# A change to a kernel

A Trainium2 kernel in raw Bass. Each change is traced through the code before it is run; then its result is given, and at the end why.

## The inputs

The reference program's inputs, by name, type and shape:

~~~text
L0_attn_input_states: float32 [2, 512, 512]
L0_attn_in_proj_w: float32 [18560, 512]
L0_attn_conv_w: float32 [10240, 1, 4]
L0_attn_conv_b: float32 [10240]
L0_attn_dt_bias: float32 [128]
L0_attn_A_log: float32 [128]
L0_attn_D: float32 [128]
L0_attn_norm_w: float32 [8192]
L0_attn_out_w: float32 [512, 8192]
L0_ffn_w1: float32 [1376, 512]
L0_ffn_w3: float32 [1376, 512]
L0_ffn_w2: float32 [512, 1376]
L0_ffn_lora_A1: float32 [16, 512]
L0_ffn_lora_B1: float32 [1376, 16]
L0_ffn_lora_A3: float32 [16, 512]
L0_ffn_lora_B3: float32 [1376, 16]
L0_ffn_lora_A2: float32 [16, 1376]
L0_ffn_lora_B2: float32 [512, 16]
~~~

## The kernel

This version passes the check below. Parts that the changes do not touch are left out, as marked.

~~~python
from contextlib import ExitStack
import concourse.bass as bass
from concourse import mybir
F32 = mybir.dt.float32
F32R = mybir.dt.float32r
ALU = mybir.AluOpType
ACT = mybir.ActivationFunctionType
P = 128
BATCH, SEQ, HID = 2, 512, 512
TOK = BATCH * SEQ
KT = HID // P
HEADS, HDIM, GROUPS = 128, 64, 8
GH = HEADS // GROUPS
GCH = GH * HDIM
CT = GCH // P
INTER = HEADS * HDIM
CHUNKS = TOK // P
SEQ_CHUNKS = SEQ // P
TILES = CT + 2
# ... lines 20 to 22 left out
FFN = 1376
FT = -(-FFN // P)
FLAST = FFN - (FT - 1) * P
RANK = 16
LORA_SCALE = 32.0 / 16.0
EPS = 1e-5
QUARTERS = 4
QH = GH // QUARTERS
RING = 2
PIECE = KT * P
GATE_PIECES = KT * GCH // PIECE
WPIECES = GATE_PIECES + CT
QV = 2
# ... lines 36 to 41 stand in the diff
LN_AT, ECUM_AT, TURN_COLS_AT, COLS_AT, FIRST_GAPS_AT = 1, (5, 7), (8, 10, 12, 14), (9, 11, 13, 15), 16
DT_AT, GAPS_TILE, SCORES_TILE = (1, 2), 7, 8
W_AT = [1 + w for w in range(GATE_PIECES)] + [1 + GATE_PIECES + w * 3 // 2 for w in range(CT)]
STACK = 3 * 2 * RANK
LA_COLS = KT * STACK + 2
NPAR = TILES * TAPS + TILES + CT
# ... lines 48 to 67 left out
def rows_of(m):
    return P if m < FT - 1 else FLAST
def build(nc, x_in, wx_in, w_in, wdt_in, par_in, dt_bias_in, a_log_in, d_in,
          w1_in, w3_in, w2_in, la_in, lb_in, l2_in, out):
    rows_dram = nc.dram_tensor("cum_scratch", (CHUNKS, HEADS, P), F32, kind="Internal").ap()
    cols_dram = nc.dram_tensor("cols_scratch", (GROUPS, P, 4 * CHUNKS * GH), F32, kind="Internal").ap()
    cdec_dram = nc.dram_tensor("cdec_scratch", (HEADS, CHUNKS), F32, kind="Internal").ap()
    with ExitStack() as ctx:
        def sb(name, shape, dt=F32):
            return ctx.enter_context(nc.sbuf_tensor(name, shape, dt))
        def sem(name):
            return ctx.enter_context(nc.semaphore(name))
        x_h, x_l = sb("x_h", [P, KT, TOK], F32R), sb("x_l", [P, KT, TOK], F32R)
# ... lines 81 to 84 left out
        raw = sb("raw", [P, 2 * RING, PIECE])
        raw_x, raw_w = raw[:, 0:RING, :], raw[:, RING:2 * RING, :]
        par = sb("par", [P, NPAR])
        acc = sb("acc", [P, CHUNKS, HID])
        ident = sb("ident", [P, P])
        causal = sb("causal", [P, P])
        minus_half = sb("minus_half", [P, 1])
        one = sb("one", [P, 1])
        cdecT = sb("cdecT", [P, CHUNKS])
        eps = sb("eps", [P, 1])
        stats = sb("stats", [P, CHUNKS, 6])
        moments = sb("moments", [P, CHUNKS, 2])
        inv_std = sb("inv_std", [P, CHUNKS])
# ... lines 98 to 100 left out
        x_ch = sb("x_ch", [P, CT, TOK])
# ... lines 102 to 106 left out
        decay = sb("decay", [P, GH, P])
        skip = sb("skip", [P, 2, GCH])
# ... lines 109 to 114 left out
        state = sb("state", [P, GCH])
# ... lines 116 to 121 stand in the diff
        w_raw = ([raw_w[:, n, :] for n in range(RING)] + [t[:, h * 512:(h + 1) * 512] for t in (xw, state) for h in range(2)]
                 + [skip[:, a, h * 512:(h + 1) * 512] for a in range(2) for h in range(2)]
# ... lines 124 to 130 stand in the diff
        sigz = y
        dtT, elastT, ecumT, ncumT = [x_ch[:, k, :] for k in range(4, 8)]
        colsT = [t[:, seq(b)] for t in (xw, state) for b in range(BATCH)]
        fw_h, fw_l = [w[:, :, :].rearrange("p k (a n) -> p (k a) n", a=2) for w in (wg_h, wg_l)]
        hid_h, hid_l = [w[:, :, :].rearrange("p (s a) n -> p s (a n)", a=2) for w in (ow_h, ow_l)]
        hidden = [x_ch[:, m, :] for m in range(CT)] + [skip[:, 0, :], skip[:, 1, :], y[:, :]]
# ... lines 137 to 141 left out
        lb_raw = lora[0:STACK, LA_COLS:LA_COLS + FFN]
        la_h, la_l = fw_h[:, FSPLIT - 1, 0:KT * STACK], fw_l[:, FSPLIT - 1, 0:KT * STACK]
        lb = [t[0:STACK, k, 0:rows_of(m)] for m, (t, k) in enumerate([(gT_h, k) for k in range(CT)]
                                                                      + [(gT_l, k) for k in range(FT - CT)])]
        low = [w[0:STACK, :, :].rearrange("p s n -> p (s n)") for w in (wx_h, wx_l)]
        a2 = [(skip[0:RANK, 1, :], y[0:RANK, :])[m // CT][:, (m % CT) * P:(m % CT) * P + rows_of(m)] for m in range(FT)]
        b2T = state[0:RANK, 512:1024]
# ... lines 149 to 164 stand in the diff
        cum0_loaded = sem("cum0_loaded")
        f_loaded = [sem(f"f_loaded{i}") for i in range(FRAW)]
        w2_loaded = [sem(f"w2_loaded{i}") for i in range(FT)]
# ... lines 168 to 170 left out
        const_ready = sem("const_ready")
# ... lines 172 to 178 stand in the diff
        x_h_ready = sem("x_h_ready")
        x_l_ready = sem("x_l_ready")
# ... lines 181 to 186 left out
        wx_l_ready = sem("wx_l_ready")
        w_h_ready = sem("w_h_ready")
        w_l_ready = sem("w_l_ready")
# ... lines 190 to 207 left out
        y_psum = sem("y_psum")
# ... lines 209 to 223 left out
        gT_l_ready = sem("gT_l_ready")
        o_psum = sem("o_psum")
        acc_ready = sem("acc_ready")
        la_h_ready = sem("la_h_ready")
        la_l_ready = sem("la_l_ready")
        lb_scaled = sem("lb_scaled")
        lb_h_ready = sem("lb_h_ready")
        lb_l_ready = sem("lb_l_ready")
        low_psum = sem("low_psum")
        low_h_ready = sem("low_h_ready")
        low_l_ready = sem("low_l_ready")
        b2_scaled = sem("b2_scaled")
        lora_psum = sem("lora_psum")
        merged = sem("merged")
        fw_h_ready = sem("fw_h_ready")
        fw_l_ready = sem("fw_l_ready")
# ... lines 240 to 243 left out
        hidden_ready = sem("hidden_ready")
# ... lines 245 to 253 left out
            return sum(1 for q in range(c) if q % SEQ_CHUNKS > 0)
# ... lines 255 to 262 stand in the diff
            return ap.rearrange("p (h d) -> p h d", h=ap.shape[1] // HDIM)
        def spread(ap, n):
            return ap.unsqueeze(2).broadcast_to([ap.shape[0], ap.shape[1], n])
# ... lines 266 to 274 left out
        def _(sp):
# ... lines 276 to 281 left out
            def load_cols(g):
                sp.dma_start(cols[:, :, :, :].rearrange("p k c h -> p (k c h)"), cols_dram[g]).then_inc(cols_loaded, 16)
                rows = cdec_dram.rearrange("(g h) c -> g (h c)", g=GROUPS)[g]
                sp.dma_start(cdec[:, :, :].rearrange("p h c -> p (h c)"),
                             rows.unsqueeze(0).broadcast_to([P, GH * CHUNKS])).then_inc(cols_loaded, 16)
                sp.dma_start(d_row[:, :], d_in[g].unsqueeze(0).broadcast_to([P, GH])).then_inc(cols_loaded, 16)
            def load_cum0(g):
                sp.dma_start(cum0[:, :], cols_dram[g, :, 0:GH]).then_inc(cum0_loaded, 16)
            def store_rows(b):
# ... lines 291 to 300 stand in the diff
                if c == 1:
# ... lines 302 to 315 left out
            def stream(g, t):
                if t + RING < TILES:
                    sp.wait_ge(wx_l_ready, g * TILES + t + 2)
                    load_wx(g, t + RING)
# ... lines 320 to 325 stand in the diff
                    for t in range(RING):
                        load_wx(following, t)
                    sp.wait_ge(w_l_ready, g * WPIECES + WPIECES)
                    for w in range(RING):
                        load_w(following, w)
# ... lines 331 to 342 stand in the diff
                    sp.wait_ge(g_ready, g * CHUNKS + CHUNKS)
                    for w in range(RING + 2, RING + 8):
                        load_w(following, w)
                    load_cols(following)
                    sp.wait_ge(sq_ready, g * CHUNKS + CHUNKS)
                    for w in range(RING + 8, RING + 10):
                        load_w(following, w)
                    sp.wait_ge(gT_psum, g * (2 * CHUNKS) + 2 * CHUNKS)
                    for w in range(RING + 10, WIDLE):
                        load_w(following, w)
            for t in range(TILES):
                stream(0, t)
                if t == 4:
# ... lines 356 to 359 left out
                    sp.dma_start(cdec_dram, cdecT[:, :]).then_inc(cdec_stored, 16)
# ... lines 361 to 367 stand in the diff
                        n = k * BATCH + b
                        sp.wait_ge(cols_out, n + 1)
                        dst = cols_dram.rearrange("g p (k b n) -> p g k b n", k=4, b=BATCH)[:, :, k, b, :]
                        sp.dma_start(dst, colsT[n % 4].rearrange("p (g n) -> p g n", g=GROUPS)).then_inc(cols_stored[n % 4], 16)
# ... lines 372 to 375 left out
            with sp.Fori(0, GROUPS - 1) as g:
                scan(g, g + 1)
                for t in range(TILES):
                    stream(g + 1, t)
# ... lines 380 to 393 stand in the diff
            sp.dma_start(b2T, l2_in[:, 0:HID]).then_inc(lora2_loaded, 16)
            sp.dma_start(skip[0:RANK, 1, :], l2_in[:, HID:HID + GCH]).then_inc(lora2_loaded, 16)
            sp.dma_start(y[0:RANK, 0:FFN - GCH], l2_in[:, HID + GCH:HID + FFN]).then_inc(lora2_loaded, 16)
            for m in range(FT):
                sp.dma_start(w2_raw[m][0:rows_of(m), :], w2_in[0:rows_of(m), m, :]).then_inc(w2_loaded[m], 16)
            for p in range(FRAW, 2 * FT):
                sp.wait_ge(fw_l_ready, p - FRAW + 1)
# ... lines 401 to 407 left out
        def _(pool):
# ... lines 409 to 411 left out
            pool.memset(minus_half[:, :], -0.5).then_inc(pool_step, 1)
            pool.memset(eps[:, :], EPS).then_inc(pool_step, 1)
            pool.wait_ge(pool_step, 5)
            pool.affine_select(out=ident[:, :], in_=ident[:, :], compare_op=ALU.not_equal, fill=1.0, base=0,
# ... lines 416 to 421 stand in the diff
                pool.tensor_tensor(wx_l[:, s, :], raw_x[:, s, :], wx_h[:, s, :].bitcast(F32),
                                   ALU.subtract).then_inc(wx_l_ready, 1)
            def w_low(g, w):
                pool.wait_ge(w_h_ready, g * WPIECES + w + 1)
                if w >= GATE_PIECES:
                    n = NORM0 + w - GATE_PIECES
                    pool.tensor_tensor(w_raw[w], w_raw[w], par[:, n:n + 1].broadcast_to([P, PIECE]),
                                       ALU.mult).then_inc(ow_scaled, 1)
                    pool.wait_ge(ow_scaled, g * CT + w - GATE_PIECES + 1)
                dst, src = w_part(w, wg_l, ow_l), w_part(w, wg_h, ow_h)
                pool.tensor_tensor(dst, w_raw[w], src.bitcast(F32), ALU.subtract).then_inc(w_l_ready, 1)
            def skip_of(g, c):
# ... lines 434 to 440 stand in the diff
                pool.wait_ge(par_loaded, g * 16 + 16)
                for n in range(HALVES):
                    if n % BATCH == 1 and n // BATCH + RING < TILES:
                        wx_low(g, n // BATCH + RING)
                    if n in W_AT:
                        w_low(g, W_AT.index(n))
            def scan(g, last):
                pool.wait_ge(cols_loaded, g * 48 + 48)
                skip_of(g, 0)
                for c in range(CHUNKS):
                    if c + 1 < CHUNKS:
                        skip_of(g, c + 1)
                    pool.wait_ge(sq_ready, g * CHUNKS + c + 1)
                    if c >= 2:
                        pool.wait_ge(acc_ready, g * CHUNKS + c - 1)
                    pool.tensor_tensor(mean_sq[:, c % 2:c % 2 + 1], ssq[:, c % 2:c % 2 + 1], eps[:, :],
                                       ALU.add).then_inc(mean_ready, 1)
# ... lines 458 to 463 stand in the diff
            with pool.Fori(0, GROUPS - 1) as g:
# ... lines 465 to 484 stand in the diff
                pool.tensor_tensor(fw_l[0:r, s, :], w2_raw[m][0:r, :], fw_h[0:r, s, :].bitcast(F32),
# ... lines 486 to 497 stand in the diff
                if t < 0:
                    act.wait_ge(wx_loaded[s], 16)
                elif s == wx_slot(-1):
                    act.wait_ge(wx_loaded[s], g * (16 * TILES // RING) + 16 * ((t + 1) // RING) + 16)
                else:
                    act.wait_ge(wx_loaded[s], g * (16 * TILES // RING) + 16 * (t // RING) + 16)
                if t >= RING:
                    act.wait_ge(proj_ready, g * HALVES + BATCH * (t - RING + 1))
                act.activation(wx_h[:, s, :], raw_x[:, s, :], ACT.Copy).then_inc(wx_h_ready, 1)
            def w_high(g, w):
                act.wait_ge(w_loaded[w], g * 16 + 16)
                if w < GATE_PIECES:
                    last = act.activation(w_part(w, wg_h, ow_h), w_raw[w], ACT.Copy)
                else:
# ... lines 512 to 521 stand in the diff
            wx_high(0, 0)
            act.wait_ge(small_loaded, 32)
            for b in range(BATCH):
                act.wait_ge(dt_psum, b + 1)
                act.activation(absz[:, seq(b)], dt_bank[b][:, :], ACT.Abs, bias=dt_bias[:, :]).then_inc(act_head, 1)
# ... lines 527 to 533 left out
            def head(n):
# ... lines 535 to 547 left out
                if n in COLS_AT:
# ... lines 549 to 551 left out
                    for b in range(BATCH):
# ... lines 553 to 556 left out
                        src = xt[b][:, :].rearrange("p (c g h) -> p g c h", c=SEQ_CHUNKS, g=GROUPS)
# ... lines 558 to 564 left out
            def tap_of(g, n):
# ... lines 566 to 569 left out
                act.activation(conv[:, n % 4, :], conv_bank[n % 4][:, :], ACT.Identity,
                               bias=par[:, CONV_B0 + t:CONV_B0 + t + 1],
# ... lines 572 to 577 left out
            def copy_x(g, c):
# ... lines 579 to 581 left out
                for h in range(2):
                    last = act.activation(skip[:, c % 2, half(h)], xt[h][:, :], ACT.Copy)
                last.then_inc(x_copied, 1)
            def copy_b(g, c):
                act.wait_ge(cb_psum, g * CHUNKS + c + 1)
# ... lines 587 to 596 stand in the diff
            def exp_of(g, c):
                for q in range(QUARTERS):
                    act.wait_ge(gap_act, (g * CHUNKS + c) * QUARTERS + q + 1)
                    act.wait_ge(gap_dve, (g * CHUNKS + c) * QUARTERS + q + 1)
                    d = decay[:, q * QH:(q + 1) * QH, :]
# ... lines 602 to 635 left out
            def scan(g, last):
                for c in range(CHUNKS):
                    if c + 1 < CHUNKS:
                        copy_x(g, c + 1)
                        copy_b(g, c + 1)
                    act.wait_ge(g_ready, g * CHUNKS + c + 1)
                    if c >= 2:
                        act.wait_ge(mean_ready, g * CHUNKS + c - 1)
                    act.activation(sg[:, :], y[:, :], ACT.Square, scale=GCH ** -0.5,
                                   accum_out=ssq[:, c % 2:c % 2 + 1]).then_inc(sq_ready, 1)
                    gT_high(g, c)
                    if not last and c >= CHUNKS - RING:
                        wx_high(g, TILES + c - CHUNKS + RING)
                    if c + 1 < CHUNKS or not last:
                        gaps_of(g, c + 1)
# ... lines 651 to 656 stand in the diff
                convolve(g + 1)
            scan(GROUPS - 1, True)
            act.wait_ge(lora_loaded, 32)
            act.wait_ge(gate_psum, GROUPS * CHUNKS)
            act.activation(la_h, la_raw, ACT.Copy).then_inc(la_h_ready, 1)
            act.activation(lb_raw, lb_raw, ACT.Copy, scale=LORA_SCALE).then_inc(lb_scaled, 1)
            def fw_high(p):
                n = KT * rows_of(p // 2)
                act.wait_ge(f_loaded[p % FRAW], 16 * (p // FRAW) + 16)
                if p == FSPLIT - 1:
                    act.wait_ge(low_psum, 2 * BATCH - 2)
                if p >= FSPLIT:
                    act.wait_ge(h_psum, (p - FSPLIT) // 2 * BATCH + BATCH)
                act.activation(fw_h[:, p % FSPLIT, 0:n], raw[:, p % FRAW, 0:n], ACT.Copy).then_inc(fw_h_ready, 1)
            def hid_high(m):
# ... lines 672 to 675 left out
                act.activation(hid_h[0:r, m % FHID, :], hidden[m][0:r, :], ACT.Copy).then_inc(hid_h_ready, 1)
            def w2_high(m):
                r, p = rows_of(m), 2 * FT + m
                if m < FSPLIT:
                    act.wait_ge(h_psum, (p - FSPLIT) // 2 * BATCH + BATCH)
                else:
# ... lines 682 to 706 stand in the diff
                    act.wait_ge(h_psum, n + 1)
                    if n >= 2:
                        act.wait_ge(hidden_ready, n - 1)
                    act.activation(silu1[0:r, b, :], proj[b][0:r, :], ACT.Silu).then_inc(h_silu, 1)
                if m + 2 < FT:
                    fw_high(2 * m + 4)
# ... lines 713 to 715 left out
                if m >= FT - 2:
                    w2_high(m - FT + 2)
            for m in range(FT):
                if m >= 2:
                    w2_high(m)
                if m >= FHID:
# ... lines 722 to 751 stand in the diff
                ins.then_inc(dve_head, 1)
# ... lines 753 to 789 left out
            def prepare_x(g, c):
                dve.wait_ge(xt_ready, g * CHUNKS + c + 1)
                for h in range(2):
                    last = dve.tensor_tensor(per_head(xdt[:, c % 2, half(h)]), per_head(xt[h][:, :]),
                                             spread(cols[:, DT, c, h * 8:h * 8 + 8], HDIM), ALU.mult)
                last.then_inc(xdt_ready, 1)
            def prepare_xw(g, c):
# ... lines 797 to 801 left out
                last = dve.tensor_tensor(per_head(xw[:, :]), per_head(xdt[:, c % 2, :]),
                                         spread(cols[:, ELAST, c, :], HDIM), ALU.mult)
                last.then_inc(xw_ready, 1)
            def prepare_cb(g, c):
# ... lines 806 to 815 stand in the diff
                    last.then_inc(gap_dve, 1)
            def prepare_scores(g, c):
                dve.wait_ge(cb_ready, g * CHUNKS + c + 1)
                for q in range(QUARTERS):
                    dve.wait_ge(exp_ready, (g * CHUNKS + c) * QUARTERS + q + 1)
                    d = decay[:, q * QH:(q + 1) * QH, :]
                    dve.tensor_tensor(d, d, cb[:, c % 2, :].unsqueeze(1).broadcast_to([P, QH, P]),
                                      ALU.mult).then_inc(score_ready, 1)
            def scale_across(g, c):
# ... lines 825 to 827 left out
                for h in range(2):
                    last = dve.tensor_tensor(per_head(proj[h][:, :]), per_head(proj[h][:, :]),
# ... lines 830 to 841 stand in the diff
                fade_state(g, c)
                dve.wait_ge(y_sum, g * CHUNKS + c + 1)
                if c % SEQ_CHUNKS > 0:
                    dve.wait_ge(z_ready, g * NINTER + n_inter(c) + 1)
                    for h in range(2):
                        last = dve.tensor_tensor(y[:, half(h)], y[:, half(h)], proj[h][:, :], ALU.add)
# ... lines 848 to 858 left out
            def advance_state(g, c):
# ... lines 860 to 865 left out
                for h in range(2):
                    if fade:
                        last = dve.tensor_tensor(state[:, half(h)], state[:, half(h)], xt[h][:, :], ALU.add)
# ... lines 869 to 882 left out
            def convolve(g, scores_tile, beside=None):
# ... lines 884 to 904 left out
                dve.wait_ge(w_l_ready, g * WPIECES + WPIECES)
# ... lines 906 to 908 left out
            def scan(g, last):
                for c in range(CHUNKS):
# ... lines 911 to 916 stand in the diff
                    if c + 1 < CHUNKS or not last:
                        prepare_gaps(g, c + 1)
                    if c + 1 < CHUNKS:
# ... lines 920 to 942 stand in the diff
                dve.wait_ge(w2_loaded[m], 16)
                w = w2_raw[m][0:r, :]
                dve.tensor_tensor(w, w, (cbb, ob)[m % 2][0:r, :], ALU.add).then_inc(merged, 1)
            def hid_low(m):
                r = rows_of(m)
# ... lines 948 to 961 left out
            for c in range(CHUNKS):
                dve.wait_ge(f_psum, c + 1)
                dve.tensor_tensor(acc[:, c, :], bank[c][:, :], acc[:, c, :], ALU.add).then_inc(result_ready, 1)
        @block.tensor
        def _(pe):
            def split_product(dst, terms, more=False):
                for k, (wh, wl, xh, xl) in enumerate(terms):
                    pe.matmul(dst, wh, xh, start=(k == 0), stop=False)
# ... lines 970 to 995 stand in the diff
                k = TURN_COLS_AT.index(n)
# ... lines 997 to 1035 left out
            def inside(g, c):
# ... lines 1037 to 1041 left out
                for h in range(GH):
                    if h % QH == 0:
# ... lines 1044 to 1050 stand in the diff
                pe.wait_ge(state_ready, g * NSTATE + n_state(c))
                pe.wait_ge(sg_ready, g * CHUNKS + c + 1)
                for h in range(2):
                    last = pe.matmul(proj[h][:, :], bcT[:, 1, tok(c)], state[:, half(h)], start=True, stop=True)
                last.then_inc(z_psum, 1)
            def new_state(g, c):
# ... lines 1057 to 1061 left out
                for h in range(2):
                    last = pe.matmul(xt[h][:, :], b_tok[:, c % 2, :], xw[:, half(h)], start=True, stop=True)
                last.then_inc(st_psum, 1)
            def turn_g(g, c):
                pe.wait_ge(g_ready, g * CHUNKS + c + 1)
                for h in range(2):
# ... lines 1068 to 1078 stand in the diff
            def project_in(g, n):
                t, b = n // BATCH, n % BATCH
                if b == 0:
                    pe.wait_ge(wx_l_ready, g * TILES + t + 2)
# ... lines 1083 to 1085 left out
            def convolve(g, first, beside=None):
# ... lines 1087 to 1090 left out
                    if beside:
                        beside(n)
# ... lines 1093 to 1099 stand in the diff
                    if c + 1 < CHUNKS:
                        turn_x(g, c + 1)
                        match(g, c + 1)
                    if c > 0:
                        inside(g, c)
                        across(g, c)
                    if c == 0:
# ... lines 1107 to 1171 stand in the diff
    import numpy as np
# ... lines 1173 to 1204 left out
    lb = np.concatenate([a["ffn_lora_B1"].T, a["ffn_lora_B3"].T] * 3, axis=0)
# ... lines 1206 to 1229 left out
~~~

## The check

Each version is built for the chip and then run in the instruction-level simulator with its race detector on. The run must end, and the outputs must be finite and agree with the reference within bounds. A version can fail by a data race, a semaphore race, a deadlock, NaN or inf, wrong values, a read of memory that it has not written, or a refusal by the build. The simulator fills memory that was never written with NaN and refuses most reads of bytes that still belong to an earlier tile. The race detector takes semaphore waits and drains, with what follows from them, as order. Queue order serves between TensorE's matmuls and transposes, except in the row-tile case below; on another engine it does not order a compute instruction's write after an earlier compute instruction's read, whatever the distance. It also counts as data races, when nothing orders them, two engines on one PSUM bank and 32-partition quadrant, reads included; two matmuls from different row tiles of one tiling mode into one bank and quadrant; and two Pool instructions in which different Q7 cores both read or both write the same 16 partitions, the cores being counted from each operand's start partition. A wait on an engine's compute instruction covers its earlier compute instructions. Most reads of SBUF or PSUM bytes last written under another tensor's name are refused, padding included.

## Change 1, to the kernel above

~~~diff
--- before.py
+++ after.py
@@ -36,6 +36,7 @@
 FRAW = 4
 FSPLIT = 8
 FHID = 4
+FLATE = 3
 CB_AT, COPY_AT, SCORES_AT = 8, 11, 13
 SILU_LAG = 3
 EARLY = 2
@@ -116,6 +117,8 @@
         ssq = sb("ssq", [P, 2])
         mean_sq = sb("mean_sq", [P, 2])
         rstd = sb("rstd", [P, 2])
+        def tok(c):
+            return slice(c * P, (c + 1) * P)
         def seq(b):
             return slice(b * SEQ, (b + 1) * SEQ)
         conv = xdt[:, :, :].rearrange("p a (b n) -> p (a b) n", b=2)
@@ -124,7 +127,10 @@
                  + [t[:, h * 512:(h + 1) * 512] for t in (sg, y) for h in range(2)])
         WIDLE = len(w_raw)
         w_raw = w_raw + [raw_w[:, n, :] for n in range(WPIECES - WIDLE)]
-        xn = skip[:, 0, :].rearrange("p (a n) -> p a n", a=2)
+        def xn(k, c):
+            if k == 0:
+                return skip[:, 0, (c % 2) * HID:(c % 2 + 1) * HID].rearrange("p (k t) -> p k t", k=KT)
+            return x_ch[:, 0:KT, tok(c)]
         absz = lnp = decay[:, 0:8, :].rearrange("p h t -> p (h t)")
         expz = fix = decay[:, 8:16, :].rearrange("p h t -> p (h t)")
         onep = dA = sg
@@ -149,16 +155,17 @@
         bank = [ctx.enter_context(nc.psum_tensor(f"bank{i}", [P, 512], F32)) for i in range(8)]
         proj, xt, yb, cbb, ob = bank[0:2], bank[2:4], bank[4:6], bank[6], bank[7]
         conv_bank = proj + yb
-        ln_bank = xt + yb
         dt_bank = (cbb, ob)
-        low_bank = proj
+        low_bank = yb
+        def norm_bank(k, c):
+            return (xt + yb)[c % 4] if k == 0 else ob if c < CHUNKS - 2 else (cbb, yb[1])[c - CHUNKS + 2]
         x_loaded = [sem(f"x_loaded{i}") for i in range(CHUNKS)]
         small_loaded = sem("small_loaded")
         wx_loaded = [sem(f"wx_loaded{i}") for i in range(RING)]
         w_loaded = [sem(f"w_loaded{i}") for i in range(WPIECES)]
         par_loaded = sem("par_loaded")
         cols_loaded = sem("cols_loaded")
-        decay_loaded = sem("decay_loaded")
+        decay_loaded = [sem(f"decay_loaded{q}") for q in range(QUARTERS)]
         rows_stored = sem("rows_stored")
         cdec_stored = sem("cdec_stored")
         cols_stored = [sem(f"cols_stored{i}") for i in range(2 * BATCH)]
@@ -172,7 +179,7 @@
         pool_step = sem("pool_step")
         stats_ready = sem("stats_ready")
         moments_ready = sem("moments_ready")
-        std_ready = sem("std_ready")
+        var_ready = sem("var_ready")
         inv_ready = sem("inv_ready")
         xn_ready = sem("xn_ready")
         xnT_psum = sem("xnT_psum")
@@ -255,8 +262,6 @@
         def n_fade(c):
             return sum(1 for q in range(c) if 0 < q % SEQ_CHUNKS < SEQ_CHUNKS - 1)
         NSTATE, NINTER, NFADE = n_state(CHUNKS), n_inter(CHUNKS), n_fade(CHUNKS)
-        def tok(c):
-            return slice(c * P, (c + 1) * P)
         def half(h):
             return slice(h * 512, (h + 1) * 512)
         def per_head(ap):
@@ -291,10 +296,10 @@
                 cs = slice(b * SEQ_CHUNKS, (b + 1) * SEQ_CHUNKS)
                 sp.dma_start(rows_dram[cs].rearrange("c h t -> h c t"),
                              ncumT[:, seq(b)].rearrange("p (c t) -> p c t", c=SEQ_CHUNKS)).then_inc(rows_stored, 16)
-            def load_decay(g, c):
-                rows = rows_dram[c].rearrange("(g h) t -> g (h t)", g=GROUPS)[g]
-                sp.dma_start(decay[:, :, :].rearrange("p h t -> p (h t)"),
-                             rows.unsqueeze(0).broadcast_to([P, GH * P])).then_inc(decay_loaded, 16)
+            def load_decay(g, c, q):
+                rows = rows_dram[c].rearrange("(n h) t -> n (h t)", h=QH)[g * QUARTERS + q]
+                sp.dma_start(decay[:, q * QH:(q + 1) * QH, :].rearrange("p h t -> p (h t)"),
+                             rows.unsqueeze(0).broadcast_to([P, QH * P])).then_inc(decay_loaded[q], 16)
             x_t = x_in.rearrange("(c p) n -> c p n", p=P)
             for c in range(CHUNKS):
                 sp.dma_start(acc[:, c, :], x_t[c]).then_inc(x_loaded[c], 16)
@@ -320,6 +325,10 @@
                 if WIDLE + t < WPIECES:
                     sp.wait_ge(w_l_ready, g * WPIECES + t + 1)
                     load_w(g, WIDLE + t)
+            def load_f(p):
+                n = KT * rows_of(p // 2)
+                src = (w1_in, w3_in)[p % 2][:, (p // 2) * PIECE:(p // 2) * PIECE + n]
+                sp.dma_start(raw[:, p % FRAW, 0:n], src).then_inc(f_loaded[p % FRAW], 16)
             def scan(g, following):
                 if following is not None:
                     sp.wait_ge(wx_l_ready, g * TILES + TILES + 1)
@@ -331,12 +340,18 @@
                     sp.wait_ge(x_ready, g * HALVES + HALVES)
                     load_cum0(following)
                     load_par(following)
+                else:
+                    sp.wait_ge(wx_l_ready, GROUPS * TILES + 1)
+                    sp.wait_ge(w_l_ready, GROUPS * WPIECES)
+                    for p in range(FRAW):
+                        load_f(p)
                 for c in range(CHUNKS):
-                    sp.wait_ge(y_psum, g * CHUNKS + c + 1)
-                    if c + 1 < CHUNKS:
-                        load_decay(g, c + 1)
-                    elif following is not None:
-                        load_decay(following, 0)
+                    for q in range(QUARTERS):
+                        sp.wait_ge(y_psum, (g * CHUNKS + c) * QUARTERS + q + 1)
+                        if c + 1 < CHUNKS:
+                            load_decay(g, c + 1, q)
+                        elif following is not None:
+                            load_decay(following, 0, q)
                 if following is not None:
                     for w in range(RING, RING + 2):
                         load_w(following, w)
@@ -361,7 +376,8 @@
                     for w in range(RING + 8, WIDLE):
                         load_w(0, w)
                     sp.wait_ge(rows_stored, 16 * BATCH)
-                    load_decay(0, 0)
+                    for q in range(QUARTERS):
+                        load_decay(0, 0, q)
                 if t >= TILES - 4:
                     k = t - TILES + 4
                     for b in range(BATCH):
@@ -380,14 +396,6 @@
             scan(GROUPS - 1, None)
             sp.dma_start(lora[:, 0:LA_COLS], la_in).then_inc(lora_loaded, 16)
             sp.dma_start(lb_raw, lb_in).then_inc(lora_loaded, 16)
-            def load_f(p):
-                n = KT * rows_of(p // 2)
-                src = (w1_in, w3_in)[p % 2][:, (p // 2) * PIECE:(p // 2) * PIECE + n]
-                sp.dma_start(raw[:, p % FRAW, 0:n], src).then_inc(f_loaded[p % FRAW], 16)
-            sp.wait_ge(wx_l_ready, GROUPS * TILES + 1)
-            sp.wait_ge(w_l_ready, GROUPS * WPIECES)
-            for p in range(FRAW):
-                load_f(p)
             sp.wait_ge(g_ready, GROUPS * CHUNKS)
             sp.wait_ge(sq_ready, GROUPS * CHUNKS)
             sp.wait_ge(gT_psum, GROUPS * CHUNKS * 2)
@@ -416,6 +424,12 @@
                                pattern=[[-1, P]], channel_multiplier=1).then_inc(const_ready, 1)
             pool.affine_select(out=causal[:, :], in_=causal[:, :], compare_op=ALU.is_ge, fill=0.0, base=0,
                                pattern=[[1, P]], channel_multiplier=-1).then_inc(const_ready, 1)
+            def norm_inverse(k, c):
+                n = k * CHUNKS + c
+                pool.wait_ge(moments_ready, n + 1)
+                pool.tensor_tensor(inv_std[:, c:c + 1], moments[:, c, 1:2], eps[:, :], ALU.add).then_inc(var_ready, 1)
+                pool.wait_ge(var_ready, n + 1)
+                pool.tensor_tensor(inv_std[:, c:c + 1], inv_std[:, c:c + 1], minus_half[:, :], ALU.pow).then_inc(inv_ready, 1)
             def wx_low(g, t):
                 pool.wait_ge(wx_h_ready, g * TILES + t + 2)
                 s = wx_slot(t)
@@ -434,7 +448,10 @@
                 pool.wait_ge(x_copied, g * CHUNKS + c + 1)
                 s = per_head(skip[:, c % 2, :])
                 pool.tensor_tensor(s, s, spread(d_row[:, :], HDIM), ALU.mult).then_inc(skip_ready, 1)
-            wx_low(0, -1)
+            for c in range(CHUNKS):
+                norm_inverse(0, c)
+                if c == 5:
+                    wx_low(0, -1)
             wx_low(0, 0)
             wx_low(0, 1)
             def weights(g):
@@ -458,6 +475,8 @@
                     pool.wait_ge(mean_ready, g * CHUNKS + c + 1)
                     pool.tensor_tensor(rstd[:, c % 2:c % 2 + 1], mean_sq[:, c % 2:c % 2 + 1], minus_half[:, :],
                                        ALU.pow).then_inc(rstd_ready, 1)
+                    if last and c > 0:
+                        norm_inverse(1, c - 1)
                     if not last and c >= CHUNKS - RING:
                         wx_low(g, TILES + c - CHUNKS + RING)
             weights(0)
@@ -465,20 +484,25 @@
                 scan(g, False)
                 weights(g + 1)
             scan(GROUPS - 1, True)
+            norm_inverse(1, CHUNKS - 1)
             pool.wait_ge(la_h_ready, 1)
             pool.tensor_tensor(la_l, la_raw, la_h.bitcast(F32), ALU.subtract).then_inc(la_l_ready, 1)
-            pool.wait_ge(la_l_ready, 1)
+            def fw_low(p):
+                n = KT * rows_of(p // 2)
+                pool.wait_ge(fw_h_ready, p + 1)
+                pool.tensor_tensor(fw_l[:, p % FSPLIT, 0:n], raw[:, p % FRAW, 0:n], fw_h[:, p % FSPLIT, 0:n].bitcast(F32),
+                                   ALU.subtract).then_inc(fw_l_ready, 1)
+            for p in range(FRAW):
+                fw_low(p)
+            pool.wait_ge(fw_l_ready, FRAW)
             pool.wait_ge(lb_h_ready, FT)
             for m in range(FT):
                 mid = slice(2 * RANK, 4 * RANK)
                 pool.tensor_tensor(lb[m][mid, :], lb_raw[mid, m * P:m * P + rows_of(m)], lb[m][mid, :].bitcast(F32),
                                    ALU.subtract).then_inc(lb_l_ready, 1)
             pool.wait_ge(lb_l_ready, FT)
-            for p in range(2 * FT):
-                n = KT * rows_of(p // 2)
-                pool.wait_ge(fw_h_ready, p + 1)
-                pool.tensor_tensor(fw_l[:, p % FSPLIT, 0:n], raw[:, p % FRAW, 0:n], fw_h[:, p % FSPLIT, 0:n].bitcast(F32),
-                                   ALU.subtract).then_inc(fw_l_ready, 1)
+            for p in range(FRAW, 2 * FT):
+                fw_low(p)
             for m in range(FT):
                 r, s = rows_of(m), (2 * FT + m) % FSPLIT
                 pool.wait_ge(w2_h_ready, m + 1)
@@ -486,12 +510,9 @@
                                    ALU.subtract).then_inc(w2_l_ready, 1)
         @block.scalar
         def _(act):
-            def norm_root(k, c):
-                act.wait_ge(moments_ready, k * CHUNKS + c + 1)
-                act.activation(inv_std[:, c:c + 1], moments[:, c, 1:2], ACT.Sqrt, bias=EPS).then_inc(std_ready, 1)
             def norm_high(k, c):
                 act.wait_ge(xnT_psum, k * CHUNKS + c + 1)
-                act.activation(x_h[:, :, tok(c)], ln_bank[c % 4][:, :].rearrange("p (k t) -> p k t", k=KT),
+                act.activation(x_h[:, :, tok(c)], norm_bank(k, c)[:, :].rearrange("p (k t) -> p k t", k=KT),
                                ACT.Copy).then_inc(x_h_ready, 1)
             def wx_high(g, t):
                 s = wx_slot(t)
@@ -512,10 +533,7 @@
                     n = NORM0 + w - GATE_PIECES
                     last = act.activation(w_part(w, wg_h, ow_h), w_raw[w], ACT.Copy, scale=par[:, n:n + 1])
                 last.then_inc(w_h_ready, 1)
-            norm_root(0, 0)
             for c in range(CHUNKS):
-                if c + 1 < CHUNKS:
-                    norm_root(0, c + 1)
                 norm_high(0, c)
                 if c == 1:
                     wx_high(0, -1)
@@ -587,10 +605,10 @@
                 act.wait_ge(cb_ready, g * CHUNKS + c + 1)
                 act.activation(b_tok[:, c % 2, :], cbb[:, P:2 * P], ACT.Copy).then_inc(b_tok_ready, 1)
             def gaps_of(g, c):
-                act.wait_ge(decay_loaded, g * (16 * CHUNKS) + 16 * c + 16)
                 if c == CHUNKS:
                     act.wait_ge(cum0_loaded, g * 16 + 16)
                 for q in range(QUARTERS):
+                    act.wait_ge(decay_loaded[q], g * (16 * CHUNKS) + 16 * c + 16)
                     for h in range(q * QH + QV, (q + 1) * QH):
                         last = act.activation(decay[:, h, :], decay[:, h, :], ACT.Relu, bias=cum_col(c, h))
                     last.then_inc(gap_act, 1)
@@ -651,6 +669,8 @@
                         exp_of(g, c + 1)
                     if c + 1 < CHUNKS:
                         gate_of(g, c + 1)
+                    if last and c > 0:
+                        norm_high(1, c - 1)
             convolve(0, head)
             with act.Fori(0, GROUPS - 1) as g:
                 scan(g, False)
@@ -682,25 +702,22 @@
                     act.wait_ge(f_step, m - FSPLIT + 1)
                 act.wait_ge(merged, m + 1)
                 act.activation(fw_h[0:r, p % FSPLIT, :], w2_raw[m][0:r, :], ACT.Copy).then_inc(w2_h_ready, 1)
-            norm_root(1, 0)
-            for c in range(CHUNKS):
-                if c + 1 < CHUNKS:
-                    norm_root(1, c + 1)
-                norm_high(1, c)
-                if c < FRAW:
-                    fw_high(c)
-                if c == FRAW:
-                    act.wait_ge(o_psum, GROUPS * CHUNKS)
-                    act.wait_ge(lb_scaled, 1)
-                    for m in range(FT):
-                        act.activation(lb[m], lb_raw[:, m * P:m * P + rows_of(m)], ACT.Copy).then_inc(lb_h_ready, 1)
-            for b in range(BATCH):
+            for p in range(FRAW):
+                fw_high(p)
+            act.wait_ge(o_psum, GROUPS * CHUNKS)
+            act.wait_ge(lb_scaled, 1)
+            for m in range(FT):
+                act.activation(lb[m], lb_raw[:, m * P:m * P + rows_of(m)], ACT.Copy).then_inc(lb_h_ready, 1)
+            def low_high(b):
                 act.wait_ge(low_psum, b + 1)
                 for k in range(2):
                     act.activation(low[k][:, seq(b)], low_bank[b][0:STACK, :], ACT.Copy,
                                    scale=masks[0:STACK, k:k + 1]).then_inc(low_h_ready, 1)
+            low_high(0)
+            norm_high(1, CHUNKS - 1)
             act.wait_ge(lora2_loaded, 48)
             act.activation(b2T, b2T, ACT.Copy, scale=LORA_SCALE).then_inc(b2_scaled, 1)
+            low_high(1)
             for m in range(FT):
                 for b in range(BATCH):
                     n, r = m * BATCH + b, rows_of(m)
@@ -722,30 +739,33 @@
                     hid_high(m)
         @block.vector
         def _(dve):
-            def norm(k):
-                for i in range(CHUNKS + 3):
-                    if i < CHUNKS:
-                        c = i
-                        if k == 0:
-                            dve.wait_ge(x_loaded[c], 16)
-                        dve.bn_stats(stats[:, c, :], acc[:, c, :]).then_inc(stats_ready, 1)
-                        dve.wait_ge(stats_ready, k * CHUNKS + c + 1)
-                        dve.bn_aggr(moments[:, c, :], stats[:, c, :]).then_inc(moments_ready, 1)
-                    if i >= 3:
-                        c = i - 3
-                        dve.wait_ge(x_h_ready, k * CHUNKS + c + 1)
-                        dve.tensor_tensor(x_l[:, :, tok(c)], ln_bank[c % 4][:, :].rearrange("p (k t) -> p k t", k=KT),
-                                          x_h[:, :, tok(c)].bitcast(F32), ALU.subtract).then_inc(x_l_ready, 1)
-                    if 1 <= i <= CHUNKS:
-                        c = i - 1
-                        dve.wait_ge(std_ready, k * CHUNKS + c + 1)
-                        dve.reciprocal(inv_std[:, c:c + 1], inv_std[:, c:c + 1]).then_inc(inv_ready, 1)
-                        dve.wait_ge(inv_ready, k * CHUNKS + c + 1)
-                        if c >= 2:
-                            dve.wait_ge(xnT_psum, k * CHUNKS + c - 1)
-                        dve.tensor_scalar(xn[:, c % 2, :], acc[:, c, :], moments[:, c, 0:1], inv_std[:, c:c + 1],
-                                          ALU.subtract, ALU.mult).then_inc(xn_ready, 1)
-            norm(0)
+            def norm_moments(k, c):
+                n = k * CHUNKS + c
+                if k == 0:
+                    dve.wait_ge(x_loaded[c], 16)
+                else:
+                    dve.wait_ge(acc_ready, (GROUPS - 1) * CHUNKS + c + 1)
+                dve.bn_stats(stats[:, c, :], acc[:, c, :]).then_inc(stats_ready, 1)
+                dve.wait_ge(stats_ready, n + 1)
+                dve.bn_aggr(moments[:, c, :], stats[:, c, :]).then_inc(moments_ready, 1)
+            def norm_apply(k, c):
+                n = k * CHUNKS + c
+                dve.wait_ge(inv_ready, n + 1)
+                if k == 0 and c >= 2:
+                    dve.wait_ge(xnT_psum, c - 1)
+                dve.tensor_scalar(xn(k, c), acc[:, c, :].rearrange("p (k t) -> p k t", k=KT), moments[:, c, 0:1],
+                                  inv_std[:, c:c + 1], ALU.subtract, ALU.mult).then_inc(xn_ready, 1)
+            def norm_low(k, c):
+                dve.wait_ge(x_h_ready, k * CHUNKS + c + 1)
+                dve.tensor_tensor(x_l[:, :, tok(c)], norm_bank(k, c)[:, :].rearrange("p (k t) -> p k t", k=KT),
+                                  x_h[:, :, tok(c)].bitcast(F32), ALU.subtract).then_inc(x_l_ready, 1)
+            for i in range(CHUNKS + 3):
+                if i < CHUNKS:
+                    norm_moments(0, i)
+                if i >= 3:
+                    norm_low(0, i - 3)
+                if 1 <= i <= CHUNKS:
+                    norm_apply(0, i - 1)
             done = [0]
             def step(ins):
                 done[0] += 1
@@ -806,10 +826,10 @@
                 dve.wait_ge(cb_psum, g * CHUNKS + c + 1)
                 dve.tensor_tensor(cb[:, c % 2, :], cbb[:, 0:P], causal[:, :], ALU.mult).then_inc(cb_ready, 1)
             def prepare_gaps(g, c):
-                dve.wait_ge(decay_loaded, g * (16 * CHUNKS) + 16 * c + 16)
                 if c == CHUNKS:
                     dve.wait_ge(cum0_loaded, g * 16 + 16)
                 for q in range(QUARTERS):
+                    dve.wait_ge(decay_loaded[q], g * (16 * CHUNKS) + 16 * c + 16)
                     for h in range(q * QH, q * QH + QV):
                         last = dve.tensor_scalar(decay[:, h, :], decay[:, h, :], cum_col(c, h), 0.0,
                                                  ALU.add, ALU.max)
@@ -830,12 +850,12 @@
                                              spread(cols[:, ECUM, c, h * 8:h * 8 + 8], HDIM), ALU.mult)
                 last.then_inc(z_ready, 1)
             def combine(g, c):
-                dve.wait_ge(y_psum, g * CHUNKS + c + 1)
                 dve.wait_ge(skip_ready, g * CHUNKS + c + 1)
                 if c > 0:
                     dve.wait_ge(sq_ready, g * CHUNKS + c)
                     dve.wait_ge(gT_psum, (g * CHUNKS + c) * 2)
                 for h in range(2):
+                    dve.wait_ge(y_psum, (g * CHUNKS + c) * QUARTERS + (h + 1) * (QUARTERS // 2))
                     last = dve.tensor_tensor(y[:, half(h)], yb[h][:, :], skip[:, c % 2, half(h)], ALU.add)
                 last.then_inc(y_sum, 1)
                 scale_across(g, c)
@@ -911,6 +931,8 @@
                     if c + 1 < CHUNKS:
                         prepare_x(g, c + 1)
                         prepare_cb(g, c + 1)
+                    if last and c > 1:
+                        norm_low(1, c - 2)
                     combine(g, c)
                     advance_state(g, c)
                     gT_low(g, c)
@@ -920,23 +942,31 @@
                         prepare_xw(g, c + 1)
                     if c > 0:
                         accumulate(g, c - 1)
+                        if last:
+                            norm_moments(1, c - 1)
                     if c + 1 < CHUNKS:
                         prepare_scores(g, c + 1)
+                    if last and c > 0:
+                        norm_apply(1, c - 1)
                 accumulate(g, CHUNKS - 1)
             convolve(0, SCORES_TILE, head)
             with dve.Fori(0, GROUPS - 1) as g:
                 scan(g, False)
                 convolve(g + 1, SCORES_AT // BATCH)
             scan(GROUPS - 1, True)
-            dve.wait_ge(acc_ready, GROUPS * CHUNKS)
-            norm(1)
-            bot = slice(4 * RANK, STACK)
-            for b in range(BATCH):
+            def low_low(b):
+                bot = slice(4 * RANK, STACK)
                 dve.wait_ge(low_h_ready, b * 2 + 2)
                 for k in range(2):
                     dve.scalar_tensor_tensor(out=low[k][bot, seq(b)], in0=low_bank[b][bot, :], scalar=masks[bot, k:k + 1],
                                              in1=low[k][bot, seq(b)].bitcast(F32), op0=ALU.mult,
                                              op1=ALU.subtract).then_inc(low_l_ready, 1)
+            norm_moments(1, CHUNKS - 1)
+            norm_low(1, CHUNKS - 2)
+            norm_apply(1, CHUNKS - 1)
+            low_low(0)
+            norm_low(1, CHUNKS - 1)
+            low_low(1)
             def merge(m):
                 r = rows_of(m)
                 dve.wait_ge(lora_psum, m + 1)
@@ -970,26 +1000,26 @@
                     pe.matmul(dst, wh, xl, start=False, stop=False)
                     last = pe.matmul(dst, wl, xh, start=False, stop=(k == len(terms) - 1 and not more))
                 return last
-            def norm_transpose(k, chunks):
-                for c in chunks:
-                    pe.wait_ge(xn_ready, k * CHUNKS + c + 1)
-                    if c >= 4:
-                        pe.wait_ge(x_l_ready, k * CHUNKS + c - 3)
-                    for q in range(KT):
-                        last = pe.transpose(ln_bank[c % 4][:, tok(q)], xn[:, c % 2, tok(q)], ident[:, :])
-                    last.then_inc(xnT_psum, 1)
+            def norm_transpose(k, c):
+                pe.wait_ge(xn_ready, k * CHUNKS + c + 1)
+                if k == 0 and c >= 4:
+                    pe.wait_ge(x_l_ready, c - 3)
+                for q in range(KT):
+                    last = pe.transpose(norm_bank(k, c)[:, tok(q)], xn(k, c)[:, q, :], ident[:, :])
+                last.then_inc(xnT_psum, 1)
             def wx_product(dst, t, b):
                 s = wx_slot(t)
                 return split_product(dst, [(wx_h[:, s, tok(q)], wx_l[:, s, tok(q)], x_h[:, q, seq(b)], x_l[:, q, seq(b)])
                                            for q in range(KT)])
             pe.wait_ge(const_ready, 2)
-            norm_transpose(0, range(CHUNKS - 1))
+            for c in range(CHUNKS - 1):
+                norm_transpose(0, c)
             pe.wait_ge(wx_l_ready, 1)
             for b in range(BATCH):
                 pe.wait_ge(x_l_ready, SEQ_CHUNKS * (b + 1))
                 wx_product(dt_bank[b][:, :], -1, b).then_inc(dt_psum, 1)
                 if b == 0:
-                    norm_transpose(0, range(CHUNKS - 1, CHUNKS))
+                    norm_transpose(0, CHUNKS - 1)
             def turn_cols(n):
                 if n not in TURN_COLS_AT:
                     return
@@ -1044,7 +1074,8 @@
                         pe.wait_ge(score_ready, (g * CHUNKS + c) * QUARTERS + h // QH + 1)
                     last = pe.matmul(yb[h // 8][:, (h % 8) * HDIM:(h % 8 + 1) * HDIM], decay[:, h, :],
                                      xdt[:, c % 2, h * HDIM:(h + 1) * HDIM], start=True, stop=True)
-                last.then_inc(y_psum, 1)
+                    if h % QH == QH - 1:
+                        last.then_inc(y_psum, 1)
             def across(g, c):
                 if c % SEQ_CHUNKS == 0:
                     return
@@ -1068,11 +1099,13 @@
                     for k in range(4):
                         last = pe.transpose(yb[h][:, tok(k)], y[:, tok(h * 4 + k)], ident[:, :])
                     last.then_inc(gT_psum, 1)
-            def project_out(g, c):
+            def project_out(g, c, last=False):
                 if c == 0:
                     pe.wait_ge(w_l_ready, g * WPIECES + WPIECES)
                 else:
                     pe.wait_ge(acc_ready, g * CHUNKS + c)
+                    if last:
+                        pe.wait_ge(x_l_ready, CHUNKS + min(c, CHUNKS - 2))
                 pe.wait_ge(gT_l_ready, (g * CHUNKS + c) * 2 + 2)
                 split_product(ob[:, :], [(gT_h[:, k, :], gT_l[:, k, :], ow_h[:, k, :], ow_l[:, k, :])
                                          for k in range(CT)]).then_inc(o_psum, 1)
@@ -1093,7 +1126,7 @@
                 gate(g, 0, (0,))
                 turn_x(g, 0)
                 gate(g, 0, (1,))
-            def scan(g):
+            def scan(g, last):
                 for c in range(CHUNKS):
                     if c == 0:
                         inside(g, c)
@@ -1107,65 +1140,78 @@
                         gate(g, 1, (0,))
                     new_state(g, c)
                     if c > 0:
-                        project_out(g, c - 1)
+                        project_out(g, c - 1, last)
                     turn_g(g, c)
                     if c + 1 < CHUNKS:
                         gate(g, c + 1, (0, 1) if c > 0 else (1,))
+                    if last and c > 0:
+                        norm_transpose(1, c - 1)
             convolve(0, 0, turn_cols)
             with pe.Fori(0, GROUPS - 1) as g:
-                scan(g)
+                scan(g, False)
                 for n in range(EARLY):
                     project_in(g + 1, n)
                 project_out(g, CHUNKS - 1)
                 convolve(g + 1, EARLY)
-            scan(GROUPS - 1)
-            project_out(GROUPS - 1, CHUNKS - 1)
-            pe.wait_ge(acc_ready, GROUPS * CHUNKS)
-            norm_transpose(1, range(CHUNKS))
-            pe.wait_ge(la_l_ready, 1)
-            for b in range(BATCH):
+            scan(GROUPS - 1, True)
+            project_out(GROUPS - 1, CHUNKS - 1, True)
+            def low_product(b):
                 pe.wait_ge(x_l_ready, CHUNKS + SEQ_CHUNKS * (b + 1))
                 split_product(low_bank[b][0:STACK, :], [
                     (la_h[:, q * STACK:(q + 1) * STACK], la_l[:, q * STACK:(q + 1) * STACK], x_h[:, q, seq(b)], x_l[:, q, seq(b)])
                     for q in range(KT)]).then_inc(low_psum, 1)
+            def second_lora(m):
+                if m >= 2:
+                    pe.wait_ge(merged, m - 1)
+                pe.matmul((cbb, ob)[m % 2][0:rows_of(m), :], a2[m], b2T, start=True, stop=True).then_inc(lora_psum, 1)
+            pe.wait_ge(la_l_ready, 1)
+            low_product(0)
             for m in range(FT):
                 r = rows_of(m)
-                pe.wait_ge(b2_scaled, 1)
                 if m >= 2:
-                    pe.wait_ge(merged, m - 1)
-                pe.matmul((cbb, ob)[m % 2][0:r, :], a2[m], b2T, start=True, stop=True).then_inc(lora_psum, 1)
+                    second_lora(m)
                 pe.wait_ge(fw_l_ready, 2 * m + 2)
                 for b in range(BATCH):
                     if m > 0:
                         pe.wait_ge(hidden_ready, (m - 1) * BATCH + b + 1)
-                    else:
-                        pe.wait_ge(lb_l_ready, FT)
-                        pe.wait_ge(low_l_ready, b * 2 + 2)
+                    elif b > 0:
+                        norm_transpose(1, CHUNKS - 1)
+                        pe.wait_ge(b2_scaled, 1)
+                        pe.wait_ge(acc_ready, GROUPS * CHUNKS)
+                        pe.wait_ge(x_l_ready, 2 * CHUNKS - 1)
+                        second_lora(0)
+                        second_lora(1)
+                        low_product(b)
                     for k, (dst, p) in enumerate(((proj[b], 2 * m), (xt[b], 2 * m + 1))):
                         s = p % FSPLIT
                         split_product(dst[0:r, :], [
                             (fw_h[:, s, q * r:(q + 1) * r], fw_l[:, s, q * r:(q + 1) * r], x_h[:, q, seq(b)], x_l[:, q, seq(b)])
                             for q in range(KT)], more=True)
+                        if m == 0:
+                            pe.wait_ge(lb_l_ready, FT)
+                            pe.wait_ge(low_l_ready, b * 2 + 2)
                         last = pe.matmul(dst[0:r, :], lb[m], low[k][:, seq(b)], start=False, stop=True)
                     last.then_inc(h_psum, 1)
-            pe.wait_ge(hidden_ready, FT * BATCH)
-            pe.wait_ge(merged, FT)
             def second(m, c):
                 r, s = rows_of(m), (2 * FT + m) % FSPLIT
                 a, b = hid_h[0:r, m % FHID, tok(c)], hid_l[0:r, m % FHID, tok(c)]
                 pe.matmul(bank[c][:, :], a, fw_h[0:r, s, :], start=(m == 0), stop=False)
                 pe.matmul(bank[c][:, :], a, fw_l[0:r, s, :], start=False, stop=False)
                 return pe.matmul(bank[c][:, :], b, fw_h[0:r, s, :], start=False, stop=(m == FT - 1))
-            for m in range(FT - FHID):
+            for m in range(FT - FLATE):
                 pe.wait_ge(hid_l_ready, m + 1)
                 pe.wait_ge(w2_l_ready, m + 1)
-                for c in range(CHUNKS):
+                for c in (4, 5, 6, 7, 0, 2, 1, 3):
+                    if m == 0 and c == 6:
+                        pe.wait_ge(merged, FT)
+                    if m == 0 and c in (0, 1):
+                        pe.wait_ge(hidden_ready, FT * BATCH - 1 + c)
                     last = second(m, c)
                 last.then_inc(f_step, 1)
             pe.wait_ge(hid_l_ready, FT)
             pe.wait_ge(w2_l_ready, FT)
             for c in range(CHUNKS):
-                for m in range(FT - FHID, FT):
+                for m in range(FT - FLATE, FT):
                     last = second(m, c)
                 last.then_inc(f_psum, 1)
 def kernel(**inputs):
~~~

### Trace

1. Hunks in order.
- `FLATE = 3`; `tok` moved up.
- `xn(k, c)`: k=0 uses halves of `skip[:, 0]`, k=1 uses `x_ch[:, 0:4, tok(c)]`.
- `low_bank = yb`. `norm_bank`: k=0 takes banks 2..5; k=1 takes `ob` for c<6, `cbb` for 6, `yb[1]` for 7.
- `decay_loaded` becomes four semaphores; `std_ready` becomes `var_ready`.
- `load_decay` is split by quarter, and `y_psum` counts four per chunk.
- `load_f(0..3)` moves into the last SP scan.
- Pool gains `norm_inverse` and `fw_low`; ACT loses `norm_root`.
- Final-norm pieces sit inside the last scan on DVE, PE, ACT and Pool.
- `gaps_of`, `prepare_gaps` and `combine` wait per quarter or per half.
- The PE tail is reordered: `low_product`, `second_lora`, `norm_transpose(1,7)` between b=0 and b=1, and bank order (4,5,6,7,0,2,1,3).

2. First norm. At c=0 Pool waits `moments_ready` 1, adds `eps`, waits `var_ready` 1, raises to -0.5, and increments `inv_ready` to 1. `eps` and `minus_half` are memset before `pool.wait_ge(pool_step, 5)`. DVE at i=1 applies. At c=2 it needs `xnT_psum` 1, the transpose of chunk 0, so half 0 is free. At c=7 it needs `xnT_psum` 6. PE at c=4 needs `x_l_ready` 1, given at i=3. Could `wx_low(0, -1)` after c=5 stall Pool? It needs ACT's `wx_high(0, -1)`, which follows `norm_high(0, 1)` only. PE needs `wx_l_ready` 1 after transposes 0..6, and inverse 6 follows with no dependence on what PE issues after that wait. The head drains.

3. Decay quarters. PE increments `y_psum` at h=3,7,11,15. SP waits `(g*8+c)*4+q+1` before overwriting quarter q, so chunk 0 gives 1..4 and chunk 7 of group 0 gives 29..32. The source row is `g*4+q` of 32 rows of four heads: group g, heads 4q..4q+3. ACT and DVE wait `decay_loaded[q]` at g*128+16c+16. For c=8 that is (g+1)*128+16, the next group's first load. Could two loads in flight share one semaphore? The load for c+1 follows PE's use of c, which follows the scores and both gap waits, so each quarter has one load outstanding.

4. `combine` waits counts 2 and 4 within the chunk. Count 2 means heads 0..7 are complete, exactly `yb[0]`, and PE is then writing only bank 5. The `sq_ready` and `gT_psum` waits still precede the write of `y`. Old-count waits on `y_psum` could exist only in left-out lines; none is printed.

5. SP's early `load_f` waits `wx_l_ready` 81, which is one plus 8*10, and `w_l_ready` 128. These are the last raw readers on Pool, and each follows the ACT read. Neither needs a decay load issued afterwards, because decay (7,0) was issued in the previous scan.

6. Last scan, `ob`, iteration 1. PE runs `project_out(0)`; DVE accumulates 0, waits `acc_ready` 57, and takes moments. Pool takes the inverse after rstd of chunk 1, and DVE writes `x_ch[:, 0:4, tok(0)]`. PE transposes into `ob`, so this comes after the accumulate read. ACT writes `x_h`; DVE's `norm_low(1,0)` comes in iteration 2. `project_out(1)` waits `x_l_ready` 9, precisely that one. Iteration 7: `project_out(6)` waits 14, chunk 5; `project_out(7)` also waits 14, because chunk 6 uses `cbb`.

7. Is there a circular wait in iteration c? PE's `project_out(c-1)` stands before `turn_g(c)` and needs `norm_low(1,c-2)`. DVE places that before `combine(c)`. Its inputs are ACT's and PE's last steps of iteration c-1, which need only DVE's last step there. `norm_apply(1,c-1)` needs Pool, which needs `sq_ready` for c and moments for c-1, both provided earlier in iteration c. Pool's `skip_of(c+1)` already stands ahead of it. No cycle appears.

8. `cbb` for chunk 6: could ACT's `copy_b(7)` still be reading? That copy precedes the Square of chunk 7, Pool waits `sq_ready` 64 before the inverse of 6, then `inv_ready` leads to DVE and `xn_ready` 15 to PE. DVE's `prepare_cb(7)` is older than its `xn_ready` increment. Ordered.

9. `x_ch` and `x_h` overwrite. The DVE write at `tok(c-1)` follows PE's `turn_x(c-1)` through `xt_ready`. `norm_high(1,c-1)` waits an `xnT_psum` increment issued after `gate(c-1)`, and a wait covers earlier PE instructions. Next is `hidden[0]`: b=0 writes columns 0..511 of `x_ch`, while `norm_transpose(1,7)` reads 896..1023. The b=1 write follows `h_psum` 2, after that transpose.

10. `yb[0]` and `yb[1]`: the last gT reads end before `project_out(7)` passes `gT_l_ready`. `norm_transpose(1,7)` writes bank 5, and `low_product(1)` waits `x_l_ready` 16, by which ACT and DVE have both read it. `low_product(0)` waits 12, so chunks 0..3 are present.

11. Tail progress. Pool: inverse 7, `la_l`, four `fw_low`, then the `lb` middle rows. The Trainium skill's GPSIMD reference says consecutive Pool instructions are no barrier between the cores; `fw_l_ready` FRAW and later `lb_l_ready` FT stand on both sides of the partition-32 operands. ACT: four `fw_high` after `gate_psum`, `lb` after `o_psum` 64, `low_high(0)`, `norm_high(1,7)`, b2T, `low_high(1)`. DVE: moments 7, low 6, apply 7, `low_low(0)`, low 7, `low_low(1)`. PE: `low_product(0)`, m=0 b=0 with `low_l_ready` 2, transpose 7, `b2_scaled`, two `second_lora`, `low_product(1)`, then `low_l_ready` 4. Each request is met by an earlier item on the other queue. PE waits no `merged` or `hidden_ready` in m=0, so either order on DVE works.

12. `second_lora(0)` writes `cbb` after `x_l_ready` 15, and `(1)` writes `ob` after `acc_ready` 64. From m=2, `merged` m-1 guards. `a2` in `skip[0:16, 1]` serves m<8, and `hidden[9]` lands there later; `y` is read at m=10 before `hidden[10]` follows h_psum. The `lora2` loads still wait `g_ready`, `sq_ready` and `gT_psum`.

13. Final product: banks 4,5 were released by `low_l_ready` 4; 6,7 wait `merged` 11; 0,2 wait `hidden_ready` 21 (m=10, b=0); 1,3 wait 22. That pairing matches `proj[b]` and `xt[b]`. `f_step` now reaches 8. `w2_high(10)` needs 3 for slot 0, last used by m=2; FHID slots 0,1,2 for m=8..10 remain distinct. At m=7 `w2_high(7)` waits `h_psum` 22, already met.

14. Operands: `xn` and the rearranged `acc` are both [128,4,128]; Pool touches SBUF only; pow is already in use there. Aliases of `lora`, `w2_raw` and `silu1` are in left-out lines and cannot be judged; SP's last wait on `y_psum` 256 does cover all decay readers.

15. Weighing. No printed line gives a fault. The riskiest new access is the final norm's use of `ob` between output projections, closed by `pe.wait_ge(x_l_ready, CHUNKS + min(c, CHUNKS - 2))`; next is `cbb` for chunk 6, closed by the chain from `sq_ready`. The forecast is that the version passes, with residual doubt over unseen waits.

Verdict before the run: it passes the check (chance of passing: 83 in 100).

### Result

The version passed the check.

## Why change 1 passed

A near version failed with a data race:

~~~text
PsumBankConflict: PSUM bank conflict (core 0): PE WRITE(bank7) and the earlier DVE READ(bank7) both use PSUM bank 7, partitions 0-31, and nothing orders them: the earlier instruction is DVE instruction #2115 and engine PE is only synchronized with DVE instructions through #2113.
Prior Instruction I-4186 : DVE TensorTensor wait:S[x_h_ready]>=9 out=[dt.float32r@x_l_set:[[4096, 128], [1024, 4], [1, 128]]] in=[dt.float32@bank7_set:[[512, 128], [1, 512]], dt.float32@x_h_set:[[4096, 128], [1024, 4], [1, 128]]] op=AluOpType.subtract  update:S[x_l_ready]++1
[cut]
~~~

From that version to this one:

~~~diff
--- before.py
+++ after.py
@@ -1105,6 +1105,6 @@
                 else:
                     pe.wait_ge(acc_ready, g * CHUNKS + c)
-                    if last and c > 1:
-                        pe.wait_ge(x_l_ready, CHUNKS + min(c, CHUNKS - 2) - 1)
+                    if last:
+                        pe.wait_ge(x_l_ready, CHUNKS + min(c, CHUNKS - 2))
                 pe.wait_ge(gT_l_ready, (g * CHUNKS + c) * 2 + 2)
                 split_product(ob[:, :], [(gT_h[:, k, :], gT_l[:, k, :], ow_h[:, k, :], ow_l[:, k, :])
~~~

It could break most easily in bank 7. In the last scan, `norm_bank(1, c)` is `ob` for chunks 0 to 5, the same bank each output projection fills.

In iteration 2, `project_out(1)` writes `ob` after `norm_transpose(1, 0)`. `acc_ready` 57 covers only `accumulate(g, 0)`, which DVE issues before its `norm_low(1, 0)`. The new line `pe.wait_ge(x_l_ready, CHUNKS + min(c, CHUNKS - 2))` asks for 9 at c=1. That is exactly the increment of `norm_low(1, 0)`, which itself waited `x_h_ready` 9, so ACT's read is ordered too. At c=6 it asks for 14, chunk 5. At c=7 it stays 14, because chunk 6 sits in `cbb`.

The near version had no such wait at c=1 and asked for one less at each later c. Its message names that DVE subtract, with `wait:S[x_h_ready]>=9` and input `bank7_set`, as #2115, while PE was ordered only through #2113. The PE write is not printed; it is likely `project_out(1)`.

The deciding rule is that two engines on one PSUM bank and quadrant need an order. The stated check and message give it, and the Trainium skill's PSUM page says such overlap raises `PSUM_COLLISION` on the chip.

The trace in hindsight. Step 6 decided it: it matched `project_out(1)` with `x_l_ready` 9 and `project_out(6)` and `project_out(7)` with 14, all of which recount correctly. Steps 7 and 8 add the missing cycle and the move to `cbb`.

Step 14 left the aliases of `lora`, `w2_raw` and `silu1` open. Step 9 leans on the unprinted bodies of `turn_x` and `gate`, and step 13 on unprinted waits of `hid_high`. The pass settles these for the simulator's checks; the chip is not run.

To carry over. When a second user is threaded between writes of one PSUM bank, match the next write's wait to the exact count of that user's last reader, at the first trip and at the trip where the bank choice changes.
